# A change to a kernel

A Trainium2 kernel in Tile. Each change is traced through the code before it is run; then its result is given, and at the end why.

## The inputs

From the reference program:

~~~python
kernel_name = 'mk_adj_resnorm_d2_adj_128_c4e846'
def setup_inputs(seed: int = 0):
    np.random.seed(seed)
    _w = jnp.asarray
    def _rec_inputs():
        import jax
        import jax.numpy as jnp
        _gk = jax.random.key(seed)
        x = -0.0003929 + 0.9999 * jax.random.normal(jax.random.fold_in(_gk, 1), (16, 1024, 128), jnp.float32)
        _a = jax.random.bernoulli(jax.random.fold_in(_gk, 2), 0.015625, (1024, 1024))
        _a = jnp.logical_or(_a, jnp.swapaxes(_a, -1, -2))
        _a = jnp.logical_or(_a, jnp.eye(1024, dtype=bool))
        _af = _a.astype(jnp.float32)
        _af = _af * jax.random.uniform(jax.random.fold_in(_gk, 3), (1024, 1024), jnp.float32, 0.05, 0.00012207)
        adj = _af
        return x, adj
    x, adj = _rec_inputs()
    def _L0_gnn_setup():
        import jax, jax.numpy as jnp
        import numpy as np
        key = jax.random.key(seed)
        k1, k2, k3, k4 = jax.random.split(key, 4)
        B, N, F_in, F_out = (16, 8192, 128, 128)
        x = jax.random.normal(k1, (B, N, F_in), dtype=jnp.float32)
        adj = jax.random.uniform(k2, (N, N), dtype=jnp.float32) / N
        stdv = 1.0 / np.sqrt(F_in)
        weight = jax.random.uniform(k3, (F_in, F_out), dtype=jnp.float32, minval=-stdv, maxval=stdv)
        bias = jax.random.uniform(k4, (F_out,), dtype=jnp.float32, minval=-stdv, maxval=stdv)
        return {'x': x, 'adj': adj, 'weight': weight, 'bias': bias}
    _L0_gnn_all = _L0_gnn_setup()
    _L0_gnn_in = {k: v for k, v in _L0_gnn_all.items() if k in ('weight', 'bias', )}
    del _L0_gnn_all
    def _L1_gnn_setup():
        import jax, jax.numpy as jnp
        import numpy as np
        B, N, D = (32, 1024, 128)
        TIME_STEP = 5
        key = jax.random.key(seed)
        ks = jax.random.split(key, 12)
        s2 = 1.0 / np.sqrt(2 * D)
        s1 = 1.0 / np.sqrt(D)
        return {'input': jax.random.normal(ks[0], (B, N, D), jnp.float32), 'in_matrix': jax.random.uniform(ks[1], (N, N), jnp.float32), 'out_matrix': jax.random.uniform(ks[2], (N, N), jnp.float32), 'w3_w': jax.random.normal(ks[3], (D, 2 * D), jnp.float32) * s2, 'w3_b': jnp.zeros((D,), jnp.float32), 'u3_w': jax.random.normal(ks[4], (D, D), jnp.float32) * s1, 'u3_b': jnp.zeros((D,), jnp.float32), 'w4_w': jax.random.normal(ks[5], (D, 2 * D), jnp.float32) * s2, 'w4_b': jnp.zeros((D,), jnp.float32), 'w5_w': jax.random.normal(ks[6], (D, 2 * D), jnp.float32) * s2, 'w5_b': jnp.zeros((D,), jnp.float32), 'u5_w': jax.random.normal(ks[7], (D, D), jnp.float32) * s1, 'u5_b': jnp.zeros((D,), jnp.float32), 'time_step': TIME_STEP}
    _L1_gnn_all = _L1_gnn_setup()
    _L1_gnn_in = {k: v for k, v in _L1_gnn_all.items() if k in ('w3_w', 'w3_b', 'u3_w', 'u3_b', 'w4_w', 'w4_b', 'w5_w', 'w5_b', 'u5_w', 'u5_b', )}
    del _L1_gnn_all
    return {
        "x": x,
        "adj": adj,
        "L0_gnn_weight": _L0_gnn_in["weight"],
        "L0_gnn_bias": _L0_gnn_in["bias"],
        "L1_gnn_w3_w": _L1_gnn_in["w3_w"],
        "L1_gnn_w3_b": _L1_gnn_in["w3_b"],
        "L1_gnn_u3_w": _L1_gnn_in["u3_w"],
        "L1_gnn_u3_b": _L1_gnn_in["u3_b"],
        "L1_gnn_w4_w": _L1_gnn_in["w4_w"],
        "L1_gnn_w4_b": _L1_gnn_in["w4_b"],
        "L1_gnn_w5_w": _L1_gnn_in["w5_w"],
        "L1_gnn_w5_b": _L1_gnn_in["w5_b"],
        "L1_gnn_u5_w": _L1_gnn_in["u5_w"],
        "L1_gnn_u5_b": _L1_gnn_in["u5_b"],
    }
~~~

## The kernel

This version passes the check below.

~~~python
from contextlib import ExitStack
import concourse.bass as bass
import concourse.tile as tile
from concourse import mybir
from concourse.bass import ts
from concourse.masks import make_identity
from concourse._compat import with_exitstack
F32 = mybir.dt.float32
AF = mybir.ActivationFunctionType
ALU = mybir.AluOpType
EPS = 1e-5
STEPS = 5
QUAD = 4
@with_exitstack
def kernel_body(
    ctx: ExitStack,
    tc: tile.TileContext,
    x: bass.AP,
    adj: bass.AP,
    w0: bass.AP,
    b0: bass.AP,
    w3_w: bass.AP,
    w3_b: bass.AP,
    u3_w: bass.AP,
    u3_b: bass.AP,
    w4_w: bass.AP,
    w4_b: bass.AP,
    w5_w: bass.AP,
    w5_b: bass.AP,
    u5_w: bass.AP,
    u5_b: bass.AP,
    out: bass.AP,
):
    nc = tc.nc
    B, N, D = x.shape
    P = 128
    C = N // P
    HALF = N // 2
    QT = N // 4
    CH = C // 2
    assert D == P and N == 1024 and B % QUAD == 0
    NQ = B // QUAD
    PSUM = bass.MemoryType.PSUM
    const = ctx.enter_context(tc.tile_pool(name="const", bufs=1))
    work = ctx.enter_context(tc.tile_pool(name="work", bufs=1))
    dram = ctx.enter_context(tc.tile_pool(name="dram", bufs=1, space=bass.MemoryType.DRAM))
    ps_m = ctx.enter_context(tc.tile_pool(name="ps_m", bufs=1, space=PSUM))
    ps_g = ctx.enter_context(tc.tile_pool(name="ps_g", bufs=3, space=PSUM))
    rows = const.tile([P, QUAD, C, D], F32, name="rows")
    hid = const.tile([P, QUAD, N], F32, name="hid")
    agg = const.tile([P, QUAD, N], F32, name="agg")
    tsum = const.tile([P, 4, 2, CH, D], F32, name="tsum")
    first = const.tile([P, 2, N], F32, name="first")
    hvs = const.tile([P, 2, HALF], F32, name="hvs")
    inner = [const.tile([P, 4, 2, 2, D], F32, name=f"inner{i}") for i in range(2)]
    ypad = [const.tile([P, C, D], F32, name=f"ypad{i}") for i in range(2)]
    z_of = [tsum[:, i].rearrange("p k c d -> p (k c d)") for i in (1, 0)]
    rh_of = [tsum[:, i].rearrange("p k c d -> p (k c d)") for i in (2, 3)]
    hid_rows = hid.rearrange("p b (c d) -> p b c d", c=C)
    saved = dram.tile([B, P, N], F32, name="saved")
    seeded = [ps_m.tile([P, HALF], F32, name=f"seeded{i}") for i in range(2)]
    pb = ps_m.tile([P, HALF], F32, name="pb")
    def bank(name):
        return ps_g.tile([P, HALF], F32, tag="g", name=name)
    def as_rows(b, src):
        return src[b].rearrange("(p c) d -> p c d", c=C)
    def load(q, dst, src_of, ks=range(QUAD)):
        for k in ks:
            nc.sync.dma_start(dst[:, k], src_of(q * QUAD + k))
    def x_rows(b):
        return as_rows(b, x)
    def saved_rows(b):
        return saved[b].rearrange("p (c d) -> p c d", c=C)
    adj_rows = adj.rearrange("(p c) m -> c p m", c=C)
    raws = [agg[:, c] if c < CH else hid[:, c - CH] for c in range(C)]
    for c in range(CH):
        (nc.sync if c % 2 == 0 else nc.scalar).dma_start(raws[c], adj_rows[c])
    load(0, rows, x_rows, (0, 1))
    for c in range(CH, C):
        (nc.sync if c % 2 == 0 else nc.scalar).dma_start(raws[c], adj_rows[c])
    load(0, rows, x_rows, (2, 3))
    ident = const.tile([P, P], F32, name="ident")
    make_identity(nc, ident)
    blk = [const.tile([P, 2, CH, HALF], F32, name=f"a{i}") for i in range(2)]
    s1 = const.tile([P, CH, HALF], F32, name="s1")
    s2 = const.tile([P, CH, HALF], F32, name="s2")
    s4 = const.tile([P, CH, HALF], F32, name="s4")
    outer = {
        1: blk[0][:, 0], 2: blk[0][:, 1], 3: s4, 4: blk[1][:, 1], 5: s1, 6: s2, 7: blk[1][:, 0],
    }
    e12 = const.tile([P, 2, 4, 2, QT], F32, name="e12")
    extra = {n: const.tile([P, 3, 2, QT], F32, name=f"e{n}") for n in range(3, 8)}
    extra.update({1: e12[:, 0], 2: e12[:, 1]})
    def quarter(n, i, j):
        return outer[n][:, 2 * j : 2 * j + 2, ts(i, QT)]
    left = {}
    for n in outer:
        e = extra[n]
        left[n] = {
            1: quarter(n, 0, 0), 2: quarter(n, 0, 1), 3: e[:, 2], 4: quarter(n, 1, 1),
            5: e[:, 0], 6: e[:, 1], 7: e[:, 3] if n < 3 else quarter(n, 1, 0),
        }
    def left_sums(a11, a12, a21, a22, s1, s2, s3, s4):
        nc.vector.tensor_add(s1, a21, a22)
        nc.vector.tensor_sub(s2, s1, a11)
        nc.vector.tensor_sub(s4, a12, s2)
        nc.vector.tensor_sub(s3, a11, a21)
    def inner_left(n):
        lt = left[n]
        left_sums(lt[1], lt[2], quarter(n, 1, 0), lt[4], lt[5], lt[6], lt[7], lt[3])
    def inner_left_12():
        a = [[blk[0][:, :, 2 * j : 2 * j + 2, ts(i, QT)] for j in range(2)] for i in range(2)]
        left_sums(*a[0], *a[1], e12[:, :, 0], e12[:, :, 1], e12[:, :, 3], e12[:, :, 2])
    def turn_adj(c):
        cols = raws[c].rearrange("p (q k) -> p k q", k=C)
        i, at = divmod(c, CH)
        for j in range(2):
            pt = bank(f"pt_adj_{c}_{j}")
            pt3 = pt.rearrange("p (k q) -> p k q", k=CH)
            for k in range(CH):
                nc.tensor.transpose(pt3[:, k, :], cols[:, j * CH + k, :], ident)
            dst = blk[i][:, j, :, ts(at, P)]
            if j == 0 and i == 0:
                nc.vector.tensor_copy(dst, pt3)
            else:
                nc.scalar.copy(dst, pt3)
    for t in (pb, *seeded):
        for k in range(CH):
            nc.tensor.matmul(t[:, ts(k, P)], ident, ident, start=(k == 0), stop=True,
                             skip_group_check=True)
    for c in range(CH):
        turn_adj(c)
    inner_left_12()
    w0_sb = const.tile([P, D], F32, name="w0_sb")
    b0_bc = const.tile([P, D], F32, name="b0_bc")
    bias = const.tile([P, 8], F32, name="bias")
    bz = const.tile([P, 1], F32, name="bz")
    br = const.tile([P, 1], F32, name="br")
    bh = const.tile([P, 1], F32, name="bh")
    power = const.tile([P, C], F32, name="power")
    nc.vector.memset(power, -0.5)
    w_t = {n: const.tile([P, D], F32, name=f"{n}_t") for n in ("w3", "w4", "w5", "u3", "u5")}
    def layer0_weights():
        nc.scalar.dma_start(w0_sb, w0)
        nc.scalar.dma_start(
            b0_bc, bass.AP(tensor=b0.tensor, offset=b0.offset, ap=[[0, P], [1, D]])
        )
    def layer1_weights():
        for j, v in enumerate((w3_b, w4_b, w5_b, u3_b, u5_b)):
            nc.scalar.dma_start(bias[:, j : j + 1], v[:, None])
        nc.vector.tensor_add(bz, bias[:, 0:1], bias[:, 3:4])
        nc.vector.tensor_add(br, bias[:, 1:2], bias[:, 3:4])
        nc.vector.tensor_add(bh, bias[:, 2:3], bias[:, 4:5])
        for n, (name, w) in enumerate(
            (("w3", w3_w), ("w4", w4_w), ("w5", w5_w), ("u3", u3_w), ("u5", u5_w))
        ):
            raw = hvs[:, n % 2]
            nc.scalar.dma_start(raw[:, : w.shape[1]], w)
            if w.shape[1] == 2 * D:
                nc.vector.tensor_add(raw[:, :D], raw[:, :D], raw[:, D : 2 * D])
            pt = bank(f"pt_{name}")
            nc.tensor.transpose(pt[:, :P], raw[:, :D], ident)
            nc.vector.tensor_copy(w_t[name], pt[:, :P])
    def layernorm(y, tag):
        stats = work.tile([P, C, 6], F32, tag="stats", bufs=2, name=f"stats_{tag}")
        mv = work.tile([P, C, 2], F32, tag="mv", bufs=2, name=f"mv_{tag}")
        for c in range(C):
            nc.vector.bn_stats(stats[:, c, :], y[:, c, :])
            nc.vector.bn_aggr(mv[:, c, :], stats[:, c, :])
        rstd = work.tile([P, C], F32, tag="rstd", bufs=2, name=f"rstd_{tag}")
        nc.vector.tensor_scalar(rstd, mv[:, :, 1], EPS, None, ALU.add)
        nc.gpsimd.tensor_tensor(rstd, rstd, power, ALU.pow)
        shift = work.tile([P, C], F32, tag="shift", bufs=2, name=f"shift_{tag}")
        nc.vector.scalar_tensor_tensor(shift, mv[:, :, 0], -1.0, rstd, ALU.mult, ALU.mult)
        for c in range(C):
            nc.scalar.activation(
                y[:, c, :], y[:, c, :], AF.Identity,
                bias=shift[:, c : c + 1], scale=rstd[:, c : c + 1],
            )
    def inner_sums(xs, dst):
        nc.vector.tensor_sub(dst[0], xs(0, 1), xs(0, 0))
        nc.vector.tensor_sub(dst[1], xs(1, 1), dst[0])
        nc.vector.tensor_sub(dst[2], xs(1, 1), xs(0, 1))
        nc.vector.tensor_sub(dst[3], xs(1, 0), dst[1])
    def blocks_of(src, ns):
        halves = src.rearrange("p b (h j c) d -> p b h j c d", h=2, j=2)
        if ns == (1, 2):
            return lambda j, k: halves[:, k, :, j]
        if ns == (3,):
            return lambda j, k: halves[:, 2 + k, 1:2, j]
        at = {(6, 7): slice(1, 3), (5, 4): slice(0, 4, 3)}[ns]
        return lambda j, k: tsum[:, at, k, 2 * j : 2 * j + 2]
    def sums_of(src, ns):
        t = inner[0 if ns in ((1, 2), (6, 7)) else 1]
        inner_sums(blocks_of(src, ns), [t[:, i, : len(ns)] for i in range(4)])
    def outer_sums(src):
        lo, hi = src[:, 0:2], src[:, 2:4]
        nc.vector.tensor_sub(tsum[:, 0], hi[:, :, :CH], lo[:, :, :CH])
        nc.vector.tensor_sub(tsum[:, 1], hi[:, :, CH:], tsum[:, 0])
        nc.vector.tensor_sub(tsum[:, 2], hi[:, :, CH:], hi[:, :, :CH])
        nc.vector.tensor_sub(tsum[:, 3], lo[:, :, CH:], tsum[:, 1])
    def chain(tag, src, ns, results, hooks, order=(1, 5, 6, 2, 7, 3, 4)):
        xs = blocks_of(src, ns)
        t = inner[0 if ns in ((1, 2), (6, 7)) else 1]
        w = len(ns) * QT
        right = {
            1: xs(0, 0), 2: xs(1, 0), 3: xs(1, 1), 4: t[:, 3], 5: t[:, 0], 6: t[:, 1], 7: t[:, 2],
        }
        def flat(t):
            return t[:, :w].rearrange("p (o q) -> p o q", o=len(ns))
        pa = ps_m.tile([P, HALF], F32, tag="a", name=f"pa_{tag}")
        pc = ps_m.tile([P, HALF], F32, tag="c", name=f"pc_{tag}")
        fa, fb, fc = flat(pa), flat(pb), flat(pc)
        x11, x12, x21, x22 = results(0, 0), results(0, 1), results(1, 0), results(1, 1)
        after = {
            1: lambda: nc.scalar.copy(fb, fa),
            5: lambda: nc.scalar.copy(x22, fc),
            6: lambda: nc.scalar.copy(x12, fb),
            2: lambda: nc.scalar.copy(x11, fa),
            7: lambda: nc.vector.tensor_add(x22, fb, x22),
            3: lambda: nc.vector.tensor_add(x12, fc, x12),
            4: lambda: nc.scalar.copy(x21, fb),
        }
        bank_of = {1: pa, 2: pa, 5: pc, 3: pc, 6: pb, 7: pb, 4: pb}
        for a in order:
            for hook in hooks.get(a, ()):
                hook()
            for o, n in enumerate(ns):
                for c in range(2):
                    nc.tensor.matmul(
                        bank_of[a][:, ts(o, QT)], right[a][:, o, c, :], left[n][a][:, c, :],
                        start=(a in (1, 5) and o == 0 and c == 0), stop=(c == 1),
                        skip_group_check=True,
                    )
            after[a]()
        for hook in hooks.get("end", ()):
            hook()
    def aggregate(tag, src, hooks):
        c12 = agg[:, 2:4, :HALF]
        room = src.rearrange("p b c d -> p b (c d)")
        def two(t):
            return t.rearrange("p (k n) -> p k n", k=2)
        def into(t):
            v = t.rearrange("p o (k i n) -> p o k i n", k=2, i=2)
            return lambda i, k: v[:, :, k, i]
        chain(f"12_{tag}", src, (1, 2), into(first), hooks.get(12, {}))
        sums_of(src, (6, 7))
        nc.vector.tensor_add(agg[:, 0:2, :HALF], two(first[:, 0]), two(first[:, 1]))
        chain(
            f"3_{tag}", src, (3,), lambda i, k: agg[:, 2 + k : 3 + k, ts(i, QT)], hooks.get(3, {}),
        )
        sums_of(src, (5, 4))
        p6, p7, p5, p4 = (room[:, k] for k in range(4))
        chain(f"67_{tag}", src, (6, 7), into(room[:, 0:2]), hooks.get(67, {}))
        nc.vector.tensor_add(p6, p6, first[:, 0])
        nc.vector.tensor_add(p7, p7, p6)
        nc.vector.tensor_add(c12, c12, two(p6))
        chain(
            f"54_{tag}", src, (5, 4), into(room[:, 2:4]), hooks.get(54, {}),
            order=(1, 5, 6, 2, 7, 4, 3),
        )
        for dst, a, b in ((0, p7, p4), (1, p7, p4), (2, p7, p5), (3, p7, p5)):
            cols = ts(dst % 2, HALF)
            nc.vector.tensor_add(agg[:, dst, HALF:], a[:, cols], b[:, cols])
            if dst >= 2:
                nc.vector.tensor_add(agg[:, dst, :HALF], agg[:, dst, :HALF], p5[:, cols])
    def project(q, k, y):
        b = q * QUAD + k
        for h in range(2):
            po = seeded[h]
            po3 = po.rearrange("p (k d) -> p k d", k=CH)
            nc.scalar.copy(po3, b0_bc[:, None, :].broadcast_to([P, CH, D]))
            for c in range(CH):
                nc.tensor.matmul(
                    po3[:, c, :], agg[:, k, ts(h * CH + c, P)], w0_sb, start=False, stop=True,
                    skip_group_check=True,
                )
            nc.vector.tensor_add(y[:, ts(h, CH), :], po3, y[:, ts(h, CH), :])
        layernorm(y, f"0_{b}")
        nc.sync.dma_start(saved_rows(b), y)
    def gate_half(tag, k, h):
        z, rh = z_of[k % 2], rh_of[k % 2]
        cols = ts(h, HALF)
        pu = bank(f"pu_{tag}_{k}_{h}")
        pz = seeded[h]
        nc.tensor.matmul(
            pu, w_t["u3"], hid[:, k, cols], start=True, stop=True, skip_group_check=True
        )
        nc.scalar.copy(pz, pu)
        nc.tensor.matmul(
            pu, w_t["w4"], agg[:, k, cols], start=False, stop=True, skip_group_check=True
        )
        nc.scalar.activation(rh[:, cols], pu, AF.Sigmoid, bias=br)
        nc.vector.tensor_mul(rh[:, cols], rh[:, cols], hid[:, k, cols])
        nc.tensor.matmul(
            pz, w_t["w3"], agg[:, k, cols], start=False, stop=True, skip_group_check=True
        )
        nc.scalar.activation(z[:, cols], pz, AF.Sigmoid, bias=bz)
    def gates(tag, k):
        for h in range(2):
            gate_half(tag, k, h)
    def update(tag, k):
        z, rh = z_of[k % 2], rh_of[k % 2]
        for h in range(2):
            cols = ts(h, HALF)
            ph = bank(f"ph_{tag}_{k}_{h}")
            nc.tensor.matmul(ph, w_t["w5"], agg[:, k, cols], start=True, stop=False)
            nc.tensor.matmul(ph, w_t["u5"], rh[:, cols], start=False, stop=True)
            hv = hvs[:, h]
            nc.scalar.activation(hv, ph, AF.Tanh, bias=bh)
            nc.vector.tensor_sub(hv, hv, hid[:, k, cols])
            nc.vector.tensor_mul(hv, hv, z[:, cols])
            nc.vector.tensor_add(hid[:, k, cols], hid[:, k, cols], hv)
    def turn(name, src):
        pt = bank(name)
        pt3 = pt.rearrange("p (k q) -> p k q", k=CH)
        for c in range(CH):
            nc.tensor.transpose(pt3[:, c, :], src(c), ident)
        return pt3
    def back_to_rows(tag, k):
        for h in range(2):
            pt = turn(f"pt_{tag}_{k}_{h}", lambda c: hid[:, k, ts(h * CH + c, P)])
            nc.scalar.copy(rows[:, k, ts(h, CH), :], pt)
    def to_hidden(q, k):
        for h in range(2):
            pt = turn(f"pt0_{q}_{k}_{h}", lambda c: rows[:, k, h * CH + c, :])
            nc.scalar.copy(hid[:, k, ts(h, HALF)], pt.rearrange("p k q -> p (k q)"))
    def finish(q, k):
        b = q * QUAD + k
        y = ypad[k % 2]
        nc.sync.dma_start(y, saved_rows(b))
        for h in range(2):
            pt = turn(f"pt1_{b}_{h}", lambda c: hid[:, k, ts(h * CH + c, P)])
            nc.vector.tensor_add(y[:, ts(h, CH), :], pt, y[:, ts(h, CH), :])
        layernorm(y, f"1_{b}")
        nc.sync.dma_start(as_rows(b, out), y)
    def call(f, *args):
        return lambda: f(*args)
    def projections(q):
        room = rooms[q % 2]
        ys = [ypad[0], ypad[1], room[:, 0], room[:, 1]]
        for k in (2, 3):
            nc.sync.dma_start(ys[k], x_rows(q * QUAD + k))
        return {a: [call(project, q, k, ys[k])] for k, a in enumerate((5, 2, 3, "end"))}
    rooms = [rows, hid_rows]
    sums_of(rows, (1, 2))
    def rest_of_left():
        for c in range(CH, C):
            turn_adj(c)
        left_sums(outer[1], outer[2], outer[7], outer[4], s1, s2, outer[7], s4)
        inner_left(3)
        sums_of(rows, (3,))
        outer_sums(rows)
        inner_left(6)
        inner_left(7)
        layer0_weights()
    for q in range(NQ):
        room = rooms[q % 2]
        hooks = {}
        if q == 0:
            hooks[12] = {2: [rest_of_left]}
            hooks[67] = {1: [call(inner_left, 5), call(inner_left, 4)]}
        else:
            sums_of(room, (1, 2))
            sums_of(room, (3,))
            outer_sums(room)
            hooks[12] = projections(q - 1)
        if q == 1:
            hooks[67] = {2: [layer1_weights]}
        def fetch(q=q):
            for k in range(2):
                nc.sync.dma_start(ypad[k], x_rows(q * QUAD + k))
            if q + 1 < NQ:
                load(q + 1, rooms[(q + 1) % 2], x_rows)
            else:
                load(0, rows, saved_rows)
        hooks.setdefault(67, {})[7] = [fetch]
        aggregate(f"x{q}", room, hooks)
    for q in range(NQ):
        for s in range(STEPS):
            tag = f"{q}_{s}"
            if s == 0:
                if q > 0:
                    load(q, rows, saved_rows)
                sums_of(rows, (1, 2))
                sums_of(rows, (3,))
                outer_sums(rows)
                if q == 0:
                    hooks = {12: projections(NQ - 1)}
                else:
                    hooks = {12: {
                        a: [call(finish, q - 1, k)] for k, a in ((1, 5), (2, 2), (3, 3))
                    }}
                hooks[3] = {6: [call(to_hidden, q, 0)], 7: [call(to_hidden, q, 1)]}
                hooks[67] = {6: [call(to_hidden, q, 2)], 7: [call(to_hidden, q, 3)]}
                hooks[54] = {}
            else:
                def rest(tag=tag):
                    back_to_rows(tag, 3)
                    sums_of(rows, (3,))
                    outer_sums(rows)
                hooks = {12: {6: [call(back_to_rows, tag, 2)], 7: [rest]}, 54: {}}
            hooks[54][4] = [call(gate_half, tag, 0, 0)]
            aggregate(tag, rows, hooks)
            last = s == STEPS - 1
            back = finish if last else back_to_rows
            at = q if last else f"{q}_{s + 1}"
            gate_half(tag, 0, 1)
            gates(tag, 1)
            update(tag, 0)
            gates(tag, 2)
            update(tag, 1)
            back(at, 0)
            gates(tag, 3)
            update(tag, 2)
            if not last:
                back(at, 1)
                sums_of(rows, (1, 2))
            update(tag, 3)
    for k in (1, 2, 3):
        finish(NQ - 1, k)
_INS = [
    "x", "adj", "L0_gnn_weight", "L0_gnn_bias",
    "L1_gnn_w3_w", "L1_gnn_w3_b", "L1_gnn_u3_w", "L1_gnn_u3_b", "L1_gnn_w4_w", "L1_gnn_w4_b",
    "L1_gnn_w5_w", "L1_gnn_w5_b", "L1_gnn_u5_w", "L1_gnn_u5_b",
]
_OUTS = [((16, 1024, 128), "float32")]
def kernel(**inputs):
    import numpy as _np
    import concourse.bacc as _bacc
    import concourse.tile as _tile
    from concourse import mybir as _mybir
    from concourse.bass_utils import run_bass_kernel_spmd as _run
    nc = _bacc.Bacc("TRN2", target_bir_lowering=False, num_devices=1)
    arrays, args = {}, []
    for name in _INS:
        a = _np.ascontiguousarray(inputs[name])
        arrays[f"in_{name}_dram"] = a
        args.append(nc.dram_tensor(f"in_{name}_dram", a.shape, _mybir.dt.from_np(a.dtype), kind="ExternalInput").ap())
    for i, (shape, dtype) in enumerate(_OUTS):
        dt = _mybir.dt.from_np(_np.dtype(dtype))
        args.append(nc.dram_tensor(f"out_{i}_dram", shape, dt, kind="ExternalOutput").ap())
    with _tile.TileContext(nc) as tc:
        kernel_body(tc, *args)
    r = _run(nc, [arrays], core_ids=[0])
    got = tuple(r.results[0][f"out_{i}_dram"] for i in range(len(_OUTS)))
    return got[0]
~~~

## The check

Each version is built for the chip and then run in the instruction-level simulator with its race detector on. The run must end, and the outputs must be finite and agree with the reference within bounds. A version can fail by a data race, a semaphore race, a deadlock, NaN or inf, wrong values, a read of memory that it has not written, or a refusal by the build. The simulator fills memory that was never written with NaN and refuses most reads of bytes that still belong to an earlier tile. Tile gives a tile its slot at its first write; tiles of one tag take their slots in the order in which the code first writes them, while other ready work may be reordered; a deadlock over slots is found when the kernel is built. The race detector takes semaphore waits and drains, with what follows from them, as order. Queue order serves between TensorE's matmuls and transposes, except in the row-tile case below; on another engine it does not order a compute instruction's write after an earlier compute instruction's read, whatever the distance. It also counts as data races, when nothing orders them, two engines on one PSUM bank and 32-partition quadrant, reads included; two matmuls from different row tiles of one tiling mode into one bank and quadrant; and two Pool instructions in which different Q7 cores both read or both write the same 16 partitions, the cores being counted from each operand's start partition. A wait on an engine's compute instruction covers its earlier compute instructions. Most reads of SBUF or PSUM bytes last written under another tensor's name are refused, padding included.

## Change 1, to the kernel above

~~~diff
--- before.py
+++ after.py
@@ -141,42 +141,49 @@
     nc.vector.memset(power, -0.5)
     w_t = {n: const.tile([P, D], F32, name=f"{n}_t") for n in ("w3", "w4", "w5", "u3", "u5")}
     def layer0_weights():
-        nc.scalar.dma_start(w0_sb, w0)
-        nc.scalar.dma_start(
-            b0_bc, bass.AP(tensor=b0.tensor, offset=b0.offset, ap=[[0, P], [1, D]])
-        )
+        nc.sync.dma_start(w0_sb, w0)
+        nc.sync.dma_start(b0_bc, bass.AP(tensor=b0.tensor, offset=b0.offset, ap=[[0, P], [1, D]]))
+    raw_of = {
+        "w3": (w3_w, hvs[:, 0, : 2 * D]), "w4": (w4_w, hvs[:, 0, 2 * D :]),
+        "w5": (w5_w, hvs[:, 1, : 2 * D]), "u3": (u3_w, hvs[:, 1, 2 * D : 3 * D]),
+        "u5": (u5_w, hvs[:, 1, 3 * D :]),
+    }
+    def load_layer1_weights():
+        for j, v in enumerate((w3_b, w4_b, w5_b, u3_b, u5_b)):
+            nc.sync.dma_start(bias[:, j : j + 1], v[:, None])
+        for w, raw in raw_of.values():
+            nc.sync.dma_start(raw, w)
     def layer1_weights():
-        for j, v in enumerate((w3_b, w4_b, w5_b, u3_b, u5_b)):
-            nc.scalar.dma_start(bias[:, j : j + 1], v[:, None])
-        nc.vector.tensor_add(bz, bias[:, 0:1], bias[:, 3:4])
+        tc.keep_in_program_order(nc.vector.tensor_add(bz, bias[:, 0:1], bias[:, 3:4]))
         nc.vector.tensor_add(br, bias[:, 1:2], bias[:, 3:4])
         nc.vector.tensor_add(bh, bias[:, 2:3], bias[:, 4:5])
-        for n, (name, w) in enumerate(
-            (("w3", w3_w), ("w4", w4_w), ("w5", w5_w), ("u3", u3_w), ("u5", u5_w))
-        ):
-            raw = hvs[:, n % 2]
-            nc.scalar.dma_start(raw[:, : w.shape[1]], w)
+        for name, (w, raw) in raw_of.items():
             if w.shape[1] == 2 * D:
-                nc.vector.tensor_add(raw[:, :D], raw[:, :D], raw[:, D : 2 * D])
+                tc.keep_in_program_order(
+                    nc.vector.tensor_add(raw[:, :D], raw[:, :D], raw[:, D : 2 * D])
+                )
             pt = bank(f"pt_{name}")
-            nc.tensor.transpose(pt[:, :P], raw[:, :D], ident)
+            tc.keep_in_program_order(nc.tensor.transpose(pt[:, :P], raw[:, :D], ident))
             nc.vector.tensor_copy(w_t[name], pt[:, :P])
-    def layernorm(y, tag):
-        stats = work.tile([P, C, 6], F32, tag="stats", bufs=2, name=f"stats_{tag}")
-        mv = work.tile([P, C, 2], F32, tag="mv", bufs=2, name=f"mv_{tag}")
-        for c in range(C):
+    def layernorm(y, tag, store):
+        n = y.shape[1]
+        stats = work.tile([P, n, 6], F32, tag=f"stats{n}", bufs=2, name=f"stats_{tag}")
+        mv = work.tile([P, n, 2], F32, tag=f"mv{n}", bufs=2, name=f"mv_{tag}")
+        for c in range(n):
             nc.vector.bn_stats(stats[:, c, :], y[:, c, :])
             nc.vector.bn_aggr(mv[:, c, :], stats[:, c, :])
-        rstd = work.tile([P, C], F32, tag="rstd", bufs=2, name=f"rstd_{tag}")
-        nc.vector.tensor_scalar(rstd, mv[:, :, 1], EPS, None, ALU.add)
-        nc.gpsimd.tensor_tensor(rstd, rstd, power, ALU.pow)
-        shift = work.tile([P, C], F32, tag="shift", bufs=2, name=f"shift_{tag}")
-        nc.vector.scalar_tensor_tensor(shift, mv[:, :, 0], -1.0, rstd, ALU.mult, ALU.mult)
-        for c in range(C):
+        rstd = work.tile([P, n], F32, tag=f"rstd{n}", bufs=2, name=f"rstd_{tag}")
+        shift = work.tile([P, n], F32, tag=f"shift{n}", bufs=2, name=f"shift_{tag}")
+        nc.gpsimd.tensor_scalar(rstd, mv[:, :, 1], EPS, None, ALU.add)
+        nc.gpsimd.tensor_tensor(rstd, rstd, power[:, :n], ALU.pow)
+        nc.gpsimd.tensor_tensor(shift, mv[:, :, 0], rstd, ALU.mult)
+        nc.gpsimd.tensor_scalar(shift, shift, -1.0, None, ALU.mult)
+        for c in range(n):
             nc.scalar.activation(
                 y[:, c, :], y[:, c, :], AF.Identity,
                 bias=shift[:, c : c + 1], scale=rstd[:, c : c + 1],
             )
+        nc.sync.dma_start(store, y)
     def inner_sums(xs, dst):
         nc.vector.tensor_sub(dst[0], xs(0, 1), xs(0, 0))
         nc.vector.tensor_sub(dst[1], xs(1, 1), dst[0])
@@ -193,12 +200,14 @@
     def sums_of(src, ns):
         t = inner[0 if ns in ((1, 2), (6, 7)) else 1]
         inner_sums(blocks_of(src, ns), [t[:, i, : len(ns)] for i in range(4)])
-    def outer_sums(src):
+    def outer_sums(src, early=True, late=True):
         lo, hi = src[:, 0:2], src[:, 2:4]
-        nc.vector.tensor_sub(tsum[:, 0], hi[:, :, :CH], lo[:, :, :CH])
-        nc.vector.tensor_sub(tsum[:, 1], hi[:, :, CH:], tsum[:, 0])
-        nc.vector.tensor_sub(tsum[:, 2], hi[:, :, CH:], hi[:, :, :CH])
-        nc.vector.tensor_sub(tsum[:, 3], lo[:, :, CH:], tsum[:, 1])
+        if early:
+            nc.vector.tensor_sub(tsum[:, 2], hi[:, :, CH:], hi[:, :, :CH])
+            nc.vector.tensor_add(tsum[:, 1], tsum[:, 2], lo[:, :, :CH])
+        if late:
+            nc.vector.tensor_sub(tsum[:, 0], hi[:, :, :CH], lo[:, :, :CH])
+            nc.vector.tensor_sub(tsum[:, 3], lo[:, :, CH:], tsum[:, 1])
     def chain(tag, src, ns, results, hooks, order=(1, 5, 6, 2, 7, 3, 4)):
         xs = blocks_of(src, ns)
         t = inner[0 if ns in ((1, 2), (6, 7)) else 1]
@@ -232,7 +241,8 @@
                         start=(a in (1, 5) and o == 0 and c == 0), stop=(c == 1),
                         skip_group_check=True,
                     )
-            after[a]()
+            with tc.high_priority():
+                after[a]()
         for hook in hooks.get("end", ()):
             hook()
     def aggregate(tag, src, hooks):
@@ -269,15 +279,16 @@
         for h in range(2):
             po = seeded[h]
             po3 = po.rearrange("p (k d) -> p k d", k=CH)
-            nc.scalar.copy(po3, b0_bc[:, None, :].broadcast_to([P, CH, D]))
+            with tc.high_priority():
+                nc.scalar.copy(po3, b0_bc[:, None, :].broadcast_to([P, CH, D]))
             for c in range(CH):
                 nc.tensor.matmul(
                     po3[:, c, :], agg[:, k, ts(h * CH + c, P)], w0_sb, start=False, stop=True,
                     skip_group_check=True,
                 )
-            nc.vector.tensor_add(y[:, ts(h, CH), :], po3, y[:, ts(h, CH), :])
-        layernorm(y, f"0_{b}")
-        nc.sync.dma_start(saved_rows(b), y)
+            with tc.high_priority():
+                nc.vector.tensor_add(y[:, ts(h, CH), :], po3, y[:, ts(h, CH), :])
+        layernorm(y, f"0_{b}", saved_rows(b))
     def gate_half(tag, k, h):
         z, rh = z_of[k % 2], rh_of[k % 2]
         cols = ts(h, HALF)
@@ -325,15 +336,18 @@
         for h in range(2):
             pt = turn(f"pt0_{q}_{k}_{h}", lambda c: rows[:, k, h * CH + c, :])
             nc.scalar.copy(hid[:, k, ts(h, HALF)], pt.rearrange("p k q -> p (k q)"))
-    def finish(q, k):
+    def finish(q, k, y, halves=False):
         b = q * QUAD + k
-        y = ypad[k % 2]
-        nc.sync.dma_start(y, saved_rows(b))
-        for h in range(2):
+        dst = as_rows(b, out)
+        for h in range(2):
+            part = y[:, ts(h, CH), :]
             pt = turn(f"pt1_{b}_{h}", lambda c: hid[:, k, ts(h * CH + c, P)])
-            nc.vector.tensor_add(y[:, ts(h, CH), :], pt, y[:, ts(h, CH), :])
-        layernorm(y, f"1_{b}")
-        nc.sync.dma_start(as_rows(b, out), y)
+            with tc.high_priority():
+                nc.vector.tensor_add(part, pt, part)
+            if halves:
+                layernorm(part, f"1_{b}_{h}", dst[:, ts(h, CH), :])
+        if not halves:
+            layernorm(y, f"1_{b}", dst)
     def call(f, *args):
         return lambda: f(*args)
     def projections(q):
@@ -343,30 +357,26 @@
             nc.sync.dma_start(ys[k], x_rows(q * QUAD + k))
         return {a: [call(project, q, k, ys[k])] for k, a in enumerate((5, 2, 3, "end"))}
     rooms = [rows, hid_rows]
-    sums_of(rows, (1, 2))
-    def rest_of_left():
+    def turn_rest():
         for c in range(CH, C):
             turn_adj(c)
+    def outer_left():
         left_sums(outer[1], outer[2], outer[7], outer[4], s1, s2, outer[7], s4)
         inner_left(3)
-        sums_of(rows, (3,))
-        outer_sums(rows)
-        inner_left(6)
-        inner_left(7)
-        layer0_weights()
     for q in range(NQ):
         room = rooms[q % 2]
         hooks = {}
         if q == 0:
-            hooks[12] = {2: [rest_of_left]}
+            hooks[12] = {
+                5: [turn_rest],
+                6: [outer_left, call(sums_of, rows, (3,))],
+                7: [call(outer_sums, rows), call(inner_left, 6), call(inner_left, 7)],
+            }
             hooks[67] = {1: [call(inner_left, 5), call(inner_left, 4)]}
+            layer0_weights()
         else:
-            sums_of(room, (1, 2))
-            sums_of(room, (3,))
-            outer_sums(room)
             hooks[12] = projections(q - 1)
-        if q == 1:
-            hooks[67] = {2: [layer1_weights]}
+            hooks[12][6] = [call(sums_of, room, (3,)), call(outer_sums, room, False, True)]
         def fetch(q=q):
             for k in range(2):
                 nc.sync.dma_start(ypad[k], x_rows(q * QUAD + k))
@@ -374,26 +384,38 @@
                 load(q + 1, rooms[(q + 1) % 2], x_rows)
             else:
                 load(0, rows, saved_rows)
+            if q == 0:
+                load_layer1_weights()
+        def ahead(room):
+            sums_of(room, (1, 2))
+            outer_sums(room, True, False)
         hooks.setdefault(67, {})[7] = [fetch]
+        hooks[54] = {2: [call(ahead, rooms[(q + 1) % 2])]}
+        if q == 1:
+            hooks[54][7] = [layer1_weights]
         aggregate(f"x{q}", room, hooks)
+    y_of = [ypad[0], ypad[1], hvs.rearrange("p h (c d) -> p (h c) d", c=CH), ypad[0]]
+    def finish_early(q, k):
+        nc.sync.dma_start(y_of[k], saved_rows(q * QUAD + k))
+        finish(q, k, y_of[k])
     for q in range(NQ):
         for s in range(STEPS):
             tag = f"{q}_{s}"
             if s == 0:
-                if q > 0:
+                hooks = {54: {}}
+                if q == 0:
+                    hooks[12] = projections(NQ - 1)
+                    hooks[12][6] = [call(sums_of, rows, (3,)), call(outer_sums, rows, False, True)]
+                else:
                     load(q, rows, saved_rows)
-                sums_of(rows, (1, 2))
-                sums_of(rows, (3,))
-                outer_sums(rows)
-                if q == 0:
-                    hooks = {12: projections(NQ - 1)}
-                else:
-                    hooks = {12: {
-                        a: [call(finish, q - 1, k)] for k, a in ((1, 5), (2, 2), (3, 3))
-                    }}
+                    sums_of(rows, (1, 2))
+                    sums_of(rows, (3,))
+                    outer_sums(rows)
+                    hooks[12] = {
+                        a: [call(finish_early, q - 1, k)] for k, a in ((1, 5), (2, 2), (3, 3))
+                    }
                 hooks[3] = {6: [call(to_hidden, q, 0)], 7: [call(to_hidden, q, 1)]}
                 hooks[67] = {6: [call(to_hidden, q, 2)], 7: [call(to_hidden, q, 3)]}
-                hooks[54] = {}
             else:
                 def rest(tag=tag):
                     back_to_rows(tag, 3)
@@ -402,23 +424,33 @@
                 hooks = {12: {6: [call(back_to_rows, tag, 2)], 7: [rest]}, 54: {}}
             hooks[54][4] = [call(gate_half, tag, 0, 0)]
             aggregate(tag, rows, hooks)
+            at = f"{q}_{s + 1}"
             last = s == STEPS - 1
-            back = finish if last else back_to_rows
-            at = q if last else f"{q}_{s + 1}"
+            end = last and q == NQ - 1
+            if end:
+                load(q, rows, saved_rows)
             gate_half(tag, 0, 1)
             gates(tag, 1)
             update(tag, 0)
             gates(tag, 2)
             update(tag, 1)
-            back(at, 0)
+            if end:
+                finish(q, 0, rows[:, 0])
+            elif last:
+                finish_early(q, 0)
+            else:
+                back_to_rows(at, 0)
             gates(tag, 3)
             update(tag, 2)
-            if not last:
-                back(at, 1)
+            if end:
+                finish(q, 1, rows[:, 1])
+            elif not last:
+                back_to_rows(at, 1)
                 sums_of(rows, (1, 2))
             update(tag, 3)
-    for k in (1, 2, 3):
-        finish(NQ - 1, k)
+            if end:
+                finish(q, 2, rows[:, 2])
+                finish(q, 3, rows[:, 3], halves=True)
 _INS = [
     "x", "adj", "L0_gnn_weight", "L0_gnn_bias",
     "L1_gnn_w3_w", "L1_gnn_w3_b", "L1_gnn_u3_w", "L1_gnn_u3_b", "L1_gnn_w4_w", "L1_gnn_w4_b",
~~~

### Trace

1. The diff, hunk by hunk.
   - `layer0_weights`: its DMAs move from the scalar to the sync queue. `raw_of` cuts `hvs` into five slices and `load_layer1_weights` fills them. `layer1_weights` only computes, with `tc.keep_in_program_order`.
   - `layernorm(y, tag, store)`: tags now carry `n`, the small arithmetic moves to GpSimd, and the store moves inside.
   - `outer_sums`: an early part writes `tsum` 2 and 1; a late part writes 0 and 3.
   - `chain` and `project`: `tc.high_priority()` goes around evacuations.
   - `finish`: takes `y` and `halves`.
   - Setup: `sums_of(rows, (1, 2))` and `rest_of_left` go; `turn_rest` and `outer_left` arrive, and the hooks move.
   - Layer 0 loop: `ahead` runs at hook 54/2, and `load_layer1_weights` runs in `fetch` at q=0.
   - Layer 1 loop: `y_of`, `finish_early`, and an ending that loads saved rows into `rows`.

2. Weight slices. HALF = 512 and D = 128. w3 takes `hvs[:, 0, 0:256]` and w4 takes 256:512. w5 takes `hvs[:, 1, 0:256]`, u3 takes 256:384 and u5 takes 384:512. All are disjoint and of the right width. They are written at q=0 and read at q=1, hook 54/7. Does anything overwrite `hvs` between? Its other users, `update` and `y_of[2]`, belong to layer 1. The slices survive.

3. `layernorm`. Every new Pool operand (`mv`, `rstd`, `shift`, `power[:, :n]`) is in SBUF, so the Trainium skill's PSUM page (GpSimd cannot touch PSUM) is not infringed. `power` has C = 8 columns and n is 4 or 8. The value is -(mean·rstd), as before. The RAW chain on Pool gets waits from Tile's tracking. `halves=True` gives n = 4: `y.shape[1]` of `rows[:, 3][:, 0:4, :]`. The destination `as_rows(b, out)[:, 0:4, :]` matches.

4. SBUF space, in bytes per partition.
   - rows, hid, agg, tsum: 65536.
   - first 8192, hvs 4096, inner 16384, ypad 8192.
   - ident 512, blk 32768, s1/s2/s4 24576, e12 16384, e3..e7 30720.
   - w0, b0_bc and w_t: 3584.
   - Sum 210944. Small constants padded to 32 bytes come to about 160. Work tiles for n=8 take 640 and for n=4 take 384.
   - Total 212128, against about 208 KiB. It fits narrowly. PSUM stays at 2+1+2+3 = 8 banks.

5. `outer_sums` algebra. Old T1 = hi1 - (hi0 - lo0). New T2 = hi1 - hi0, and T1 = T2 + lo0, the same value. T0 and T3 are unchanged in form, and T3 reads T1. For q>=1 the late call in 12/6 needs T1 from `ahead`, which ran in the previous group's 54/2. It did.

6. Does `ahead` at 54/2 overwrite something that chain 54 still reads? Chain (5,4) reads `tsum` at `slice(0, 4, 3)`, which is 0 and 3, and `inner[1]`. `ahead` writes `tsum` 1 and 2 and `inner[0]`. Those were read by chain (6,7), which was traced earlier, so the WAR is tracked. The source is `rooms[(q+1)%2]`, filled by `fetch` at 67/7, ahead of 54/2. At q=3, `ahead(rooms[0])` reads `rows` loaded from `saved`. That matches `load(0, rows, saved_rows)`; batches 0 to 3 were projected during q=1. The suspicion closes for every trip from q=0's hook onward.

7. `inner[1]` for later trips: `sums_of(room, (3,))` at 12/6 follows chain 54 of the previous group and precedes chain 3. Late `tsum` 0 and 3 at 12/6 precede `sums_of(src, (5, 4))`. Both orders hold.

8. First trip, q=0. `aggregate("x0", rows, ...)` begins at once with `chain("12_x0", src, (1, 2), ...)`. Inside, `t = inner[0 if ns in ((1, 2), (6, 7)) else 1]` is `inner[0]`, and `right[5] = t[:, 0]`, 6 is `t[:, 1]`, 7 is `t[:, 2]`, 4 is `t[:, 3]`. Which line writes `inner[0]` before order item 5? The old code had the bare `sums_of(rows, (1, 2))` before the loop, and the diff removes it.

9. Candidates for a replacement writer at q=0.
   - The q==0 branch sets hooks and calls `layer0_weights()`, which writes `w0_sb` and `b0_bc`.
   - Hook 5 is `turn_rest`, which writes `blk[1]` through `turn_adj`.
   - Hook 6 is `outer_left` plus `sums_of(rows, (3,))`, where ns (3,) selects `inner[1]`.
   - Hook 7 is `outer_sums` (only `tsum`) and `inner_left` 6 and 7 (only the left extras).
   - `inner_left_12()`, earlier, writes `e12`.
   - `ahead` is first reached at hook 54/2 of q=0, after chain 12 has been traced.
   - `sums_of(src, (6, 7))` also writes `inner[0]`, but after chain 12.

   No line writes `inner[0]` in time.

10. Run by hand: item a=1 multiplies `xs(0, 0)` of `rows`, which is written by `load`. Item a=5, o=0, c=0 issues a matmul with operand `inner[0][:, 0, 0, 0, :]`. These bytes belong to a tile with no earlier write. The tracker has no producer to wait on, so no schedule supplies the values. The operand is untouched SBUF, either NaN fill or a refused read. Items 6, 2-side sums, 7 and 4 are contaminated likewise.

11. Remaining places, briefly. For q>0, s=0 in layer 1, `sums_of(rows, (1, 2))` is present explicitly. For q=0, s=0 it comes from `ahead` at the last x group. For s>0 it follows `back_to_rows(at, 1)`. At the ending, `load(q, rows, saved_rows)` follows `aggregate`'s reads of `room`, and the transposes then read `hid`; `finish` k=0..3 adds into `rows[:, k]`. `y_of[2]` on `hvs` is read by `finish_early(q-1, 2)` before the next group's `update` writes it. `y_of[3]` reuses `ypad[0]` after k=0, with tracked waits. The definitions of `tc.high_priority` and `keep_in_program_order` are not printed; nothing rests on them.

12. Weighing. The weight staging, the `tsum` split and the ending all hold. The dropped `sums_of(rows, (1, 2))` leaves the very first chain reading `inner[0]` before any write. This is certain on every schedule and is met before any output exists. NaN in the results would be only its consequence, so a read of never-written memory is the forecast, with a builder refusal or a NaN report as lesser alternatives.

Verdict before the run: it reads memory that it has not written, or goes out of bounds (chance of passing: 3 in 100).

### Result

The version read memory that it had not written, or went out of bounds.

~~~text
RuntimeError: Attempt to read data for sbuf tensor inner0_75 (id: 12) accessed memory that's uninitialized
~~~

## Trying a fix

Steps 8 to 10 found it: `inner0_75` is the tile named `inner0`, that is `inner[0]`, and the 75 and id 12 are only labels. A writer is needed before item 5 of `12_x0`; later trips have `ahead`, so one call before the loop suffices.

~~~diff
--- before.py
+++ after.py
@@ -358,4 +358,5 @@
         return {a: [call(project, q, k, ys[k])] for k, a in enumerate((5, 2, 3, "end"))}
     rooms = [rows, hid_rows]
+    sums_of(rows, (1, 2))
     def turn_rest():
         for c in range(CH, C):
~~~

The call writes all four sums of `inner[0]` for both blocks from loaded `rows`, before the first chain reads them. It adds four vector instructions and no tile, so the space totals stay. Later trips keep `ahead`. The old error stopped the run early, so a race or wrong value in the moved weight loads, the Pool arithmetic or the new ending could still appear, but their reads and writes follow in order. Chance of passing: 92 in 100.

The patched version passed the check.

The run confirms that the call supplies the missing sums: the patched version passed, though it was not run on a chip. It cures the fault, adds no order beyond what the data needs, and gives up nothing of the early sums for later groups. The forecast's four added instructions recount correctly. The pass covers the moved weight loads, the Pool arithmetic and the new ending together; no run tested any of those hunks alone.

## Why change 1 failed

The rule is the check's own: no read of memory that the kernel has not written. Before the change, the bare `sums_of(rows, (1, 2))` ahead of the layer 0 loop protected the first chain. By the code a chip would be harmed too: whatever SBUF held would enter the products of layer 0's first group (not run).

The trace in hindsight. Steps 8 to 10 decided it, and the result confirms their finding.

Step 1 is loose in "around evacuations": in `project` one of the two `tc.high_priority()` blocks holds the copy of `b0_bc` into PSUM, which fills the bank before the matmuls. Nothing rests on it.

Step 9 is false in "`inner_left` 6 and 7 (only the left extras)". For n = 6 and 7, `lt[7]` is `quarter(n, 1, 0)`, so they also write into `outer[6]` (`s2`) and `outer[7]` (`blk[1][:, 0]`). Neither is `inner[0]`, so the finding stands.

Step 10 lists "2-side sums" as contaminated. If item 2 is meant, `right[2]` is `xs(1, 0)` and `pa` holds items 1 and 2 alone, so it is clean; 6, 7 and 4 are as said. The list leaves out item 3, whose operand is clean but whose matmuls add onto item 5's sums in `pc`.

The space sum of 212128 bytes recounts correctly. The patched version's pass settles the doubts of steps 2 to 7 and 11 for the simulator.

To carry over. When a change moves a producer into a hook that works one group ahead, trace the first group by hand and find the line that still fills its buffer before the first read.
